# A change to a kernel

A Trainium2 kernel in raw Bass for eight cores. Each change is traced through the code before it is run; then its result is given, and at the end why.

## The inputs

From the reference program:

~~~python
kernel_name = 'mk_hybrid_d1_jaxref_r4_8f8ef9'
~~~

The reference program's inputs, by name, type and shape, before any split over the cores:

~~~text
L0_attn_a_x: float32 [8, 1024, 256]
L0_attn_a_wq: float32 [256, 256]
L0_attn_a_wk: float32 [256, 256]
L0_attn_a_wv: float32 [256, 256]
L0_attn_a_wo: float32 [256, 256]
L0_attn_a_wg1: float32 [256, 128]
L0_attn_a_wg2: float32 [128, 256]
L0_attn_a_norm_w: float32 [256]
L0_attn_b_Wq: float32 [256, 256]
L0_attn_b_bq: float32 [256]
L0_attn_b_Wk: float32 [256, 256]
L0_attn_b_bk: float32 [256]
L0_attn_b_Wv: float32 [256, 256]
L0_attn_b_bv: float32 [256]
L0_attn_b_Wo: float32 [256, 256]
L0_attn_b_bo: float32 [256]
L0_ffn_w_gate: float32 [704, 256]
L0_ffn_w_up: float32 [704, 256]
L0_ffn_w_down: float32 [256, 704]
~~~

## The kernel

This version passes the check below. Parts that the changes do not touch are left out, as marked.

~~~python
import numpy as np
from contextlib import ExitStack
import concourse.bass as bass
from concourse import mybir
F32 = mybir.dt.float32
BF16 = mybir.dt.bfloat16
I32 = mybir.dt.int32
ALU = mybir.AluOpType
ACT = mybir.ActivationFunctionType
AX = mybir.AxisListType
P = 128
D = 256
KD = D // P
INNER = 704
# ... lines 15 to 55 left out
def spread(ap, n):
    return ap.unsqueeze(2).to_broadcast([P, n, FP4_BLOCK])
class Quantiser:
    def __init__(self, nc, done, q):
        self.nc, self.done, self.q = nc, done, q
# ... lines 61 to 79 left out
    def divide(self, dve, j):
        q, p = self.q, j % 2
        dve.wait_ge(self.done[q.name + "_inv"], j + 1)
        self.nc.vector.tensor_tensor(blocks(q.data[:, p, :]), blocks(q.data[:, p, :]),
                                     spread(q.inv[:, p, :], q.n), ALU.mult).then_inc(self.done[q.name + "_normed"], 1)
# ... lines 85 to 89 left out
    def roundings(self, dve, j):
        q, p = self.q, j % 2
        dve.wait_ge(self.done[q.name + "_power"], j + 1)
        self.nc.vector.tensor_scalar(q.magic[:, p, :], q.magic[:, p, :], 1.0, ROUND, ALU.max,
                                     ALU.mult).then_inc(self.done[q.name + "_magic"], 1)
    def round_all(self, pool, j):
# ... lines 96 to 100 left out
        self.nc.gpsimd.tensor_tensor(q.data[:, p, :], q.data[:, p, :], q.magic[:, p, :],
                                     ALU.subtract).then_inc(self.done[q.name + "_rounded"], 1)
    def rescale(self, dve, j):
# ... lines 104 to 107 left out
        self.nc.vector.tensor_tensor(blocks(q.out[:, p, :]), blocks(q.data[:, p, :]),
                                     spread(q.scale[:, p, :], q.n), ALU.mult).then_inc(self.done[q.name + "q"], 1)
# ... lines 110 to 113 left out
class Front:
# ... lines 115 to 117 left out
        self.done, self.b = Sems(nc, ctx, tag), buffers
# ... lines 119 to 122 left out
        p, done = j % 2, self.done
# ... lines 124 to 129 left out
        p, done, rstd = j % 2, self.done, self.b["rstd"]
# ... lines 131 to 136 left out
    def normalise(self, dve, j):
        p, done = j % 2, self.done
# ... lines 139 to 141 left out
        self.nc.vector.tensor_scalar(self.b["xn"][:, p, :], self.x[:, j, :], self.b["mv"][:, p, 0:1],
                                     self.b["rstd"][:, p, :], ALU.subtract, ALU.mult).then_inc(done["xn"], 1)
# ... lines 144 to 147 left out
def in_slots(slot, first, end, unroll=2):
    for t in range(first, end):
        slot(t, t % unroll)
def ffn_phase(nc, mem, tag, tiles, weights, front, attention=None, stores=(), stored=None):
# ... lines 152 to 158 stand in the diff
        def sb(name, shape, dt=F32):
            return ctx.enter_context(nc.sbuf_tensor(f"{tag}_{name}", shape, dt))
        def ps(name, shape, dt=F32):
            return ctx.enter_context(nc.psum_tensor(f"{tag}_{name}", shape, dt))
        def there(j):
            return 0 <= j < tiles
        ident, minus_half = mem["ident"], mem["minus_half"]
        wgT, wuT, wdT = weights
        xq = front.b["xq"]
        xqT = sb("xqT", [P, 2, KD, P])
        silu = sb("silu", [P, 2, INNER])
        h = sb("h", [P, 2, INNER])
        hscale = sb("hscale", [P, 2, HB])
        hinv = sb("hinv", [P, 2, HB])
# ... lines 173 to 186 stand in the diff
        def ahead(j):
# ... lines 188 to 195 stand in the diff
        block = phase.enter_context(nc.Block())
        @block.sync
# ... lines 198 to 206 stand in the diff
            if stores:
                sp.wait_ge(stored, 16 * len(stores))
        @block.vector
        def _(dve):
            V = nc.vector
            def gated(j, p):
                dve.wait_ge(done["silu"], j + 1)
# ... lines 214 to 221 stand in the diff
                dve.wait_ge(done["p_stats"], c + 1)
                if c >= 2:
                    dve.wait_ge(done["p_xn"], c - 1)
                V.bn_aggr(proj.mv[:, c % 2, :], proj.stats[:, :]).then_inc(done["p_moments"], 1)
            def project_normalise(c):
# ... lines 227 to 229 left out
                V.tensor_scalar(proj.xn[:, c % 2, :], x[:, c, :], proj.mv[:, c % 2, 0:1], proj.rstd[:, c % 2, :],
                                ALU.subtract, ALU.mult).then_inc(done["p_xn"], 1)
            def project_bias(c):
                dve.wait_ge(done["p_qk_out"], c + 1)
                V.tensor_tensor(proj.qk[:, c % 2, :], proj.qk[:, c % 2, :], proj.w["bias"][:, 0:2 * D],
                                ALU.add).then_inc(done["p_qk"], 1)
# ... lines 236 to 260 stand in the diff
                if ahead(t + 3):
                    front.normalise(dve, t + 3)
                for n in range(STAGES):
# ... lines 264 to 281 left out
                    if proj and n == 5 and t >= ROPE_TAIL and there(t - ROPE_LAG):
                        dve.wait_ge(done["p_cosq"], t - ROPE_LAG + 1)
# ... lines 284 to 286 left out
                    if n == 4:
                        if there(t - 1):
                            H.rescale(dve, t - 1)
                        if ahead(t + 2):
# ... lines 291 to 296 stand in the diff
            G = nc.gpsimd
            def project_deviation(c):
                pool.wait_ge(done["p_moments"], c + 1)
                G.tensor_scalar(proj.rstd[:, c % 2, :], proj.mv[:, c % 2, 1:2], EPS, None,
                                ALU.add).then_inc(done["p_var_eps"], 1)
                pool.wait_ge(done["p_var_eps"], c + 1)
                G.tensor_tensor(proj.rstd[:, c % 2, :], proj.rstd[:, c % 2, :], minus_half[:, :],
                                ALU.pow).then_inc(done["p_rstd"], 1)
            def project_rope(c):
# ... lines 306 to 318 stand in the diff
                pool.wait_ge(done["p_sinq"], c + 1)
                G.tensor_tensor(proj.cosq[:, c % 2, :], proj.cosq[:, c % 2, :], proj.sinq[:, :],
                                ALU.add).then_inc(done["p_roped"], 1)
            def project_values(c):
                pool.wait_ge(done["p_v_out"], c + 1)
                G.tensor_tensor(
                    attention["V"][:, c, 0:HEADS_B * VW].rearrange("p (h n) -> p h n", n=VW)[:, :, 0:DH],
                    proj.v[:, :].rearrange("p (h d) -> p h d", d=DH),
                    proj.w["bias"][:, 2 * D:3 * D].rearrange("p (h d) -> p h d", d=DH),
# ... lines 328 to 335 stand in the diff
                if proj and there(t - ROPE_LAG):
                    project_rope(t - ROPE_LAG)
                    if t < ROPE_TAIL:
                        project_rope_sum(t - ROPE_LAG)
# ... lines 340 to 350 left out
        def _(act):
            A = nc.scalar.activation
            def project_turned(c):
# ... lines 354 to 356 left out
                A(proj.xnT[:, :, :], proj.bank_turned(c, "x")[:, 0:KD, :], ACT.Copy).then_inc(done["p_xnT"], 1)
            def project_qk_out(c):
                act.wait_ge(done["p_qk_mm"], c + 1)
                if c >= 2:
                    act.wait_ge(done["p_roped"], c - 1)
                A(proj.qk[:, c % 2, :], proj.bank(c, "qk"), ACT.Copy).then_inc(done["p_qk_out"], 1)
            def project_v_out(c):
                act.wait_ge(done["p_v_mm"], c + 1)
# ... lines 365 to 389 stand in the diff
                    act.wait_ge(done["h_turned"], t)
                    if t - 1 >= 2:
                        act.wait_ge(done["down"], t - 2)
                    A(hqT[:, 1 - p, 0:HK - 1, :], hT_ps[:, 0:HK - 1, :], ACT.Copy)
                    A(hqT[0:tail, 1 - p, HK - 1, :], hT_ps[0:tail, HK - 1, :],
                      ACT.Copy).then_inc(done["hqT"], 1)
                if there(t + 2):
                    act.wait_ge(done["x_turned"], t + 3)
# ... lines 398 to 430 stand in the diff
                    pe.wait_ge(done["p_qk_out"], c)
                for k in range(KD):
                    last = nc.tensor.matmul(proj.bank(c, "qk"), proj.xnT[:, k, :], proj.w["qkv"][:, k, 0:2 * D],
                                            start=k == 0, stop=k == KD - 1)
                last.then_inc(done["p_qk_mm"], 1)
            def project_v(c):
                pe.wait_ge(done["p_v_out"] if proj.alone(c) else done["p_qk_out"], c + (not proj.alone(c)))
# ... lines 438 to 440 left out
                last.then_inc(done["p_v_mm"], 1)
            def project_turn_x(c):
# ... lines 443 to 452 stand in the diff
                for k in range(KD):
                    last = nc.tensor.transpose(proj.bank_turned(c, "x")[:, k, :], proj.xn[:, c % 2, k * P:(k + 1) * P],
                                               ident[:, :])
                last.then_inc(done["p_x_turned"], 1)
            def slot(t, p):
                if there(t + 1):
# ... lines 459 to 472 stand in the diff
                        pe.wait_ge(done["hqT"], t - 1)
                    for k in range(HK):
                        rows = tail if k == HK - 1 else P
# ... lines 476 to 478 left out
                if there(t + 2):
                    pe.wait_ge(done["xq"], t + 3)
                    if t + 2 >= 1:
                        pe.wait_ge(done["xqT"], t + 2)
                    if there(t - 2):
                        pe.wait_ge(done["x"], t - 1)
                    for k in range(KD):
# ... lines 486 to 497 stand in the diff
                    pe.wait_ge(done["hqT"], t)
                    pe.wait_ge(done["xqT"], min(t + 3, tiles))
                    if t - 1 >= 1:
                        pe.wait_ge(done["x"], t - 1)
                    for k in range(HK):
                        rows = tail if k == HK - 1 else P
# ... lines 504 to 509 stand in the diff
        phase.close()
# ... lines 511 to 523 left out
WEIGHT_PIECE = 640
PIECES = {slot: (slot + 1,) for slot in range(-1, 6)}
FIRST_TURN_SLOT = CHUNKS - 1
FFN_HK = -(-INNER // P)
WEIGHT_COLS = 2 * FFN_HK * D + KD * INNER
WEIGHT_PIECES = -(-WEIGHT_COLS // WEIGHT_PIECE)
TURN_GROUPS = {FIRST_TURN_SLOT: ([], [0, 1]), FIRST_TURN_SLOT + 1: ([2, 3], [4, 5]),
               FIRST_TURN_SLOT + 2: ([6, 7], [8])}
def weight_groups(held):
    wgT, wuT, wdT = held
    tail = INNER - (FFN_HK - 1) * P
    groups = []
    for t, wT in enumerate((wgT, wuT)):
        for r in range(0, FFN_HK, 2):
            blocks = [((t * FFN_HK + r + e) * D + k * P, P, tail if r + e == FFN_HK - 1 else P)
                      for k in range(KD) for e in range(2)]
            if r + 2 < FFN_HK:
                copies = [(P, lambda bank: bank.rearrange("p (k n) -> p k n", k=KD), wT[:, :, r * P:(r + 2) * P])]
            else:
                copies = [(P, lambda bank: bank.rearrange("p (k n) -> p k n", k=KD)[:, :, 0:P + tail],
                           wT[:, :, r * P:INNER])]
            groups.append((blocks, copies))
    first = 2 * FFN_HK * D
# ... lines 547 to 554 left out
def gla_phase(nc, mem, tag, tiles, w, loads, lent, held, attention, front):
    x = mem["x"]
    H2 = HEADS_A * P
    with ExitStack() as ctx:
        done = Sems(nc, ctx, tag)
        def sb(name, shape, dt=F32):
            return ctx.enter_context(nc.sbuf_tensor(f"{tag}_{name}", shape, dt))
        def ps(name, shape, dt=F32):
            return ctx.enter_context(nc.psum_tensor(f"{tag}_{name}", shape, dt))
        def there(j):
            return 0 <= j < tiles
        def hands_on(j):
            return j < tiles - 1
        ident, ident_b, minus_half = mem["ident"], mem["ident_b"], mem["minus_half"]
# ... lines 569 to 630 left out
        def piece(n):
            first, end = n * WEIGHT_PIECE, min((n + 1) * WEIGHT_PIECE, WEIGHT_COLS)
# ... lines 633 to 640 left out
        def halves(ap, L):
            return ap.rearrange("p (b a l) -> p b a l", a=2, l=L)
        def products(p, i):
            n = H2 >> i
            at = 2 * H2 - 2 * n
# ... lines 646 to 675 left out
        def _(dve):
# ... lines 677 to 708 left out
            def deltas(j, p, n):
                flat = turn[:, p, :, :].rearrange("p a n -> p (a n)")
                name, before = (("delta1", "theta"), ("delta2", "delta1"), ("delta", "delta2"))[n]
# ... lines 712 to 721 left out
            def query_level(j, p, i):
# ... lines 723 to 727 left out
                L = LEVELS[i - 1]
                dve.wait_ge(done["scores%d" % (i - 1)], j + 1)
                first = product_pairs(p, i - 1)[:, :, 0].unsqueeze(2).to_broadcast([P, H2 // 2 // L, L])
# ... lines 731 to 738 left out
            def take_level(j, p, i):
                L = LEVELS[i]
# ... lines 741 to 897 left out
        def _(pool):
            G = nc.gpsimd
            def key_products(j, p, i):
                pool.wait_ge(done["decay" if i == 1 else "prod%d" % (i - 1)], j + 1)
                pairs = product_pairs(p, i - 1)
# ... lines 903 to 910 left out
            def key_level(j, p, i):
                L = LEVELS[i - 1]
                pool.wait_ge(done["scores%d" % (i - 1)], j + 1)
                second = product_pairs(p, i - 1)[:, :, 1].unsqueeze(2).to_broadcast([P, H2 // 2 // L, L])
                first, first_s = (halves(ap[:, p, :], L)[:, :, 0, :] for ap in (kk, ks))
# ... lines 916 to 989 left out
        def _(act):
            A = nc.scalar.activation
# ... lines 992 to 1074 left out
            def slot(t, p):
# ... lines 1076 to 1079 left out
                before, after = TURN_GROUPS.get(t, ([], []))
# ... lines 1081 to 1109 left out
        def _(pe):
# ... lines 1111 to 1129 left out
            def scores(j, p, i):
                L = LEVELS[i]
# ... lines 1132 to 1202 left out
            def project_output(j, p):
                pe.wait_ge(done["oT"], j + 1)
                pe.wait_ge(done["xnT"], min(j + 5, tiles))
# ... lines 1206 to 1208 left out
            def turn_weights(n):
                if n == 0:
                    pe.wait_ge(done["w_quantised"], WEIGHT_PIECES)
                    pe.wait_ge(done["q0"], tiles)
                if n == 1:
                    pe.wait_ge(done["gate"], tiles)
# ... lines 1215 to 1220 left out
            def slot(t, p):
# ... lines 1222 to 1225 left out
                before, after = TURN_GROUPS.get(t, ([], []))
# ... lines 1227 to 1266 left out
        done.reset()
HEADS_B, DH = 16, 16
# ... lines 1269 to 1287 stand in the diff
PHASE_STARTS = [STEPS.index((ph, 0)) for ph in range(len(PHASES))]
def phase_units(ph):
    qh = PHASES[ph][0]
    return [(i, hh, half) for i in range(HALF_TILES * qh, HALF_TILES * (qh + 1)) for hh in range(GROUP)
            for half in range(qh + 1)]
UNITS = [(ph,) + u for ph in range(len(PHASES)) for u in phase_units(ph)]
UNITS_END = [sum(len(phase_units(p)) for p in range(ph + 1)) for ph in range(len(PHASES))]
LEAD = 3
EARLY_UNITS = UNITS_END[0] + 3 * len(phase_units(1)) // 4
# ... lines 1297 to 1303 left out
def step_cost(m):
    ph, kt = STEPS[m]
    first = max(0, kt * P - PHASES[ph][0] * QHALF)
    return STEP_WEIGHT * GROUP * (2 * (QHALF - first) + P * (kt * P >= PHASES[ph][0] * QHALF))
def schedule():
    u, first, ends = EARLY_UNITS, [], [0]
# ... lines 1310 to 1330 left out
    for m, (ph, s) in enumerate(STEPS):
# ... lines 1332 to 1344 left out
MISC_USES = misc_uses()
def misc_before(use, n):
    at = [u[0:2] for u in MISC_USES].index((use, n))
    return MISC_USES[at - 1][2:] if at else None
class Projection:
    def __init__(self, sb, ps, done, attention):
        self.w, self.done = attention["w"], done
# ... lines 1352 to 1355 left out
        self.xnT = sb("p_xnT", [P, KD, P])
        self.qk = sb("p_qk", [P, 2, 2 * D])
# ... lines 1358 to 1399 stand in the diff
    with ExitStack() as ctx:
        done = Sems(nc, ctx, tag)
        def sb(name, shape, dt=F32):
            return ctx.enter_context(nc.sbuf_tensor(f"{tag}_{name}", shape, dt))
        def ps(name, shape, dt=F32):
            return ctx.enter_context(nc.psum_tensor(f"{tag}_{name}", shape, dt))
        ident, ident_b = mem["ident"], mem["ident_b"]
# ... lines 1407 to 1419 left out
        misc = ps("misc", [P, 512])
# ... lines 1421 to 1432 left out
        def _(sp):
            for ph, (qh, g) in enumerate(PHASES):
                sp.wait_ge(done["max_rows"], ph + 1)
# ... lines 1436 to 1438 left out
        def _(dve):
            VE = nc.vector
            def max_units(units):
                for u in units:
                    ph, i, hh, half = UNITS[u]
# ... lines 1444 to 1447 left out
            def max_end(ph):
# ... lines 1449 to 1458 left out
                VE.tensor_tensor(max_parts[:, 1, :], minus_max[:, :], max_parts[:, 0, :],
                                 ALU.subtract).then_inc(done["max_parts"], 1)
            def divide_half(ph):
                qh, g = PHASES[ph]
                dve.wait_ge(done["OT_turned"], ph + 1)
                turned = misc[:, :].rearrange("p (i h n) -> p i h n", i=4, h=GROUP)
                VE.reciprocal(recip[:, :, :], turned[:, :, :, DH]).then_inc(done["recip"], 1)
                dve.wait_ge(done["recip"], ph + 1)
                VE.tensor_tensor(
# ... lines 1468 to 1470 left out
                    ALU.mult).then_inc(done["att"], 1)
# ... lines 1472 to 1498 left out
            divide_half(len(PHASES) - 1)
            for c in range(HALF_TILES, TILES_B):
# ... lines 1501 to 1507 stand in the diff
                        front.deviation(pool, j)
                    for j in range(front.READY):
                        front.x_rows.round_all(pool, j)
                pool.wait_ge(done["x_sum"], c + 1)
                nc.gpsimd.tensor_tensor(x[:, c, :], x[:, c, :], w["bo"][:, :], ALU.add).then_inc(done["x"], 1)
        @block.scalar
        def _(act):
            A = nc.scalar.activation
            def take_half(ph):
                act.wait_ge(done["weighted"], PHASE_STARTS[ph + 1] if ph + 1 < len(PHASES) else len(STEPS))
                if ph > 0:
                    act.wait_ge(done["OT_turned"], ph)
                A(OT[:, :], OT_ps[:, :], ACT.Copy).then_inc(done["OT"], 1)
            def rows_out(ph):
# ... lines 1522 to 1524 left out
                A(max_rows[:, :], misc_max, ACT.Copy).then_inc(done["max_rows"], 1)
            def turned_out(c):
# ... lines 1527 to 1529 left out
                A(attT[:, c % 2, :, :], turn_bank(c)[:, 0:D].rearrange("p (k t) -> p k t", t=P),
                  ACT.Copy).then_inc(done["attT"], 1)
# ... lines 1532 to 1550 left out
        def _(pe):
# ... lines 1552 to 1559 stand in the diff
                    pe.wait_ge(done["unit_max"], u - UNIT_RING + 1)
                h = PHASES[ph][1] * GROUP + hh
                last = mm(MX[:, u % UNIT_RING, 0:keys], QT[:, PHASES[ph][0], h, at:at + P],
# ... lines 1563 to 1567 left out
            def wait_misc(use, n):
                before = misc_before(use, n)
                if before:
                    pe.wait_ge(done[before[0]], before[1])
            def turn_maxima(ph):
                pe.wait_ge(done["max_parts"], ph + 1)
                wait_misc("max", ph)
                nc.tensor.transpose(misc_max, max_parts[:, :, :].rearrange("p s n -> p (s n)"),
                                    ident_b[:, :]).then_inc(done["max_turned"], 1)
# ... lines 1577 to 1593 left out
            def weigh(m):
# ... lines 1595 to 1600 left out
                for hh in range(GROUP):
                    at = (g * GROUP + hh) * VW
# ... lines 1603 to 1611 left out
            def turn_output(c):
                pe.wait_ge(done["att"], GROUPS * (c // HALF_TILES + 1))
# ... lines 1614 to 1674 left out
def hybrid_block(nc, x_in, out, a, b, f, consts):
    HK = -(-INNER // P)
    tail = INNER - (HK - 1) * P
    with ExitStack() as ctx:
        def sb(name, shape, dt=F32):
            return ctx.enter_context(nc.sbuf_tensor(name, shape, dt))
        def sem(name):
            return ctx.enter_context(nc.semaphore(name))
        x = sb("x_all", [P, BATCH * CHUNKS, D])
        mem = {"x": x, "ident": sb("ident", [P, P]), "ident_b": sb("ident_b", [P, P], BF16),
# ... lines 1685 to 1687 left out
        x_loaded, rows_loaded, ident_loaded = sem("x_loaded"), sem("rows_loaded"), sem("ident_loaded")
        gla_loaded, att_loaded = sem("gla_loaded"), sem("att_loaded")
        masks_loaded, zeroed, stored = sem("masks_loaded"), sem("zeroed"), sem("stored")
# ... lines 1691 to 1696 left out
        att_w = {"qkv": wt("qkv", [P, KD, 3 * D]), "bias": wt("bias", [P, 3 * D]),
                 "cos": wt("cos", [P, TILES_B, DH]), "sin": wt("sin", [P, TILES_B, DH]),
                 "wo": wt("wo", [P, KD, D]), "bo": wt("bo", [P, D]),
                 "mask_q": wt("mask_q", [P, P], BF16), "mask_k": wt("mask_k", [P, P], BF16)}
# ... lines 1701 to 1709 stand in the diff
                          (att_w["bias"][:, n * D:(n + 1) * D], to_all(b[bm]))]
        att_loads += [(att_w["wo"][:], by_rows(b["Wo"])), (att_w["bo"][:], to_all(b["bo"]))]
        fronts = front_buffers(lambda name, shape: sb("front_" + name, shape))
        front1 = Front(nc, ctx, "ffn1", mem, fronts)
        with ExitStack() as first_half:
# ... lines 1715 to 1724 left out
            rows = lent[:, 0:WEIGHT_COLS]
            with nc.Block() as block:
# ... lines 1727 to 1733 left out
                    nc.gpsimd.tensor_copy(mem["ident_b"][:], mem["ident"][:])
                @block.sync
                def _(sp):
                    sp.dma_start(mem["ident"][:], consts["ident"]).then_inc(ident_loaded, 16)
                    sp.dma_start(x[:, :, :], x_in.rearrange("(c p) d -> p c d", p=P)
                                 ).then_inc(x_loaded, 16)
                    for dst, src in gla_loads:
                        sp.dma_start(dst, src).then_inc(gla_loaded, 16)
                    sp.wait_ge(ident_loaded, 16)
                    sp.wait_ge(zeroed, 2)
# ... lines 1744 to 1753 left out
            loads = {"masks": masks_loaded, "score_masks": masks,
                     "later_counts": [(att_loaded, 16 * len(att_loads))], "x": x_loaded, "rows": rows_loaded,
                     "gla": gla_loaded, "gla_count": 16 * len(gla_loads),
                     "level_masks": consts["level_masks"], "later": later,
# ... lines 1758 to 1764 stand in the diff
        ffn_phase(nc, mem, "ffn2", CHUNKS, ffn_w, front2, None,
                  [(out[c * P:(c + 1) * P, :], x[:, c, :]) for c in range(CHUNKS)], stored)
def shape_constants():
    eye = np.eye(P, dtype=np.float32)
    after = np.triu(np.ones((P, P), np.float32), 1) * MASKED
    inv_freq = (1.0 / 10000.0 ** (np.arange(0, DH, 2, dtype=np.float32) / DH)).astype(np.float32)
    angle = (np.arange(SEQ, dtype=np.float32)[:, None] * inv_freq).astype(np.float32).astype(np.float64)
    cos, sin = np.cos(angle), np.sin(angle)
    by_tile = lambda t: np.ascontiguousarray(
        t.reshape(TILES_B, P, DH).transpose(1, 0, 2).astype(np.float32))
    row, col = np.arange(P)[:, None], np.arange(P // 2)
# ... lines 1776 to 1782 left out
        "cos": by_tile(np.repeat(cos, 2, axis=1)),
        "sin": by_tile(np.stack([-sin, sin], axis=-1).reshape(SEQ, DH)),
    }
def kernel(**inputs):
# ... lines 1787 to 1790 left out
    def given(name, array):
        arrays[name] = array
        return nc.dram_tensor(name, array.shape, mybir.dt.from_np(array.dtype), kind="ExternalInput").ap()
    def plain(name):
        return given(name, np.ascontiguousarray(inputs[name]))
    def turned(name):
        return given(name, np.ascontiguousarray(np.asarray(inputs[name]).T))
    tokens = np.asarray(inputs["L0_attn_a_x"])
    x_in = nc.dram_tensor("x", tokens.shape[1:], F32, kind="ExternalInput").ap()
    a = {n: plain("L0_attn_a_" + s) for n, s in (("wq", "wq"), ("wk", "wk"), ("wv", "wv"), ("wo", "wo"),
# ... lines 1801 to 1813 stand in the diff
    hybrid_block(nc, x_in, out, a, b, f, consts)
    result = run_bass_kernel_spmd(nc, [dict(arrays, x=np.ascontiguousarray(tokens[core])) for core in range(CORES)],
                                  core_ids=list(range(CORES)))
    return np.stack([result.results[core]["out"] for core in range(CORES)])
~~~

## The check

Each version is built for the chip and then run in the instruction-level simulator with its race detector on. The run must end, and the outputs must be finite and agree with the reference within bounds. A version can fail by a data race, a semaphore race, a deadlock, NaN or inf, wrong values, a read of memory that it has not written, or a refusal by the build. The simulator fills memory that was never written with NaN and refuses most reads of bytes that still belong to an earlier tile. The race detector takes semaphore waits and drains, with what follows from them, as order. Queue order serves between TensorE's matmuls and transposes, except in the row-tile case below; on another engine it does not order a compute instruction's write after an earlier compute instruction's read, whatever the distance. It also counts as data races, when nothing orders them, two engines on one PSUM bank and 32-partition quadrant, reads included; two matmuls from different row tiles of one tiling mode into one bank and quadrant; and two Pool instructions in which different Q7 cores both read or both write the same 16 partitions, the cores being counted from each operand's start partition. A wait on an engine's compute instruction covers its earlier compute instructions. Most reads of SBUF or PSUM bytes last written under another tensor's name are refused, padding included.

## Change 1, to the kernel above

~~~diff
--- before.py
+++ after.py
@@ -152,7 +152,6 @@
     HB = INNER // FP4_BLOCK
     HK = -(-INNER // P)
     tail = INNER - (HK - 1) * P
-    HALF = INNER // 2
     x = mem["x"]
     with ExitStack() as ctx:
         done = front.done
@@ -173,14 +172,14 @@
         hmagic = sb("hmagic", [P, 2, INNER])
         hq = sb("hq", [P, 2, INNER])
         hqT = sb("hqT", [P, 2, HK, P])
-        gate_ps = ps("gate_ps", [P, 2, 512])
-        up_ps = ps("up_ps", [P, 2, 512])
+        wide_ps = ps("wide_ps", [P, 3, 512])
+        flat_ps = wide_ps[:, :, :].rearrange("p a n -> p (a n)")
+        gate_ps, up_ps = flat_ps[:, 0:INNER], flat_ps[:, INNER:2 * INNER]
+        GATE_PIECES, UP_PIECES = ((0, 512), (512, INNER)), ((0, 1024 - INNER), (1024 - INNER, INNER))
         hT_ps = ps("hT_ps", [P, 8, P])
         shared_ps = ps("shared_ps", [P, 2, D])
         xT_ps = shared_ps[:, 0, :].rearrange("p (k n) -> p k n", k=KD)
         down_ps = shared_ps[:, 1, :]
-        def halves(ap):
-            return ap.rearrange("p (a n) -> p a n", a=2)
         X = front.x_rows
         H = Quantiser(nc, done, Quantised(name="h", made="h", n=HB, data=h, scale=hscale, inv=hinv, magic=hmagic,
                                           out=hq))
@@ -188,8 +187,8 @@
             return front.READY <= j < tiles
         if attention:
             proj = Projection(sb, ps, done, attention)
-            proj.free_banks = [ap[:, a, :] for ap in (gate_ps, up_ps) for a in range(2)]
-            last_slot = tiles + PARTS_LAG + 1
+            proj.free_banks = [wide_ps[:, a, :] for a in range(3)]
+            last_slot = tiles + ROWS_LAG + 1
         else:
             proj, last_slot = None, tiles + 2
         phase = ctx.enter_context(ExitStack())
@@ -198,9 +197,6 @@
         def _(sp):
             if proj:
                 sp.wait_ge(attention["filled"], 2 * 16)
-                parts_out(sp, attention, done["p_part2"], 0)
-                rows_in(sp, attention, 0)
-                parts_out(sp, attention, done["p_part2"], 1)
             for n, (to, source) in enumerate(stores):
                 sp.wait_ge(done["x"], tiles * (n + 1) // len(stores))
                 sp.dma_start(to, source).then_inc(stored, 16)
@@ -214,8 +210,7 @@
                 dve.wait_ge(done["up"], j + 1)
                 if j >= 2:
                     dve.wait_ge(done["hq"], j - 1)
-                V.tensor_tensor(halves(h[:, p, :]), up_ps[:, :, 0:HALF], halves(silu[:, p, :]),
-                                ALU.mult).then_inc(done["h"], 1)
+                V.tensor_tensor(h[:, p, :], up_ps, silu[:, p, :], ALU.mult).then_inc(done["h"], 1)
             def project_stats(c):
                 dve.wait_ge(done["x"], c + 1)
                 V.bn_stats(proj.stats[:, :], x[:, c, :]).then_inc(done["p_stats"], 1)
@@ -236,25 +231,29 @@
             def project_cosines(c):
                 dve.wait_ge(done["p_qk"], c + 1)
                 if c >= 2:
-                    dve.wait_ge(done["p_turned"], c - 1)
-                out, both = (ap[:, c % 2, :].rearrange("p (a d h) -> p a d h", a=2, h=HEADS_B)
-                             for ap in (proj.cosq, proj.qk))
-                V.tensor_tensor(out, both, proj.w["cos"][:, c, :].unsqueeze(1).unsqueeze(3).to_broadcast(
-                    [P, 2, DH, HEADS_B]), ALU.mult).then_inc(done["p_cosq"], 1)
+                    dve.wait_ge(done["p_part0"], c - 1)
+                out, both = (proj.by_head(ap[:, c % 2, :]) for ap in (proj.cosq, proj.qk))
+                V.tensor_tensor(out, both, proj.w["cos"][:, c, :].unsqueeze(1).to_broadcast(
+                    [P, 2 * HEADS_B, DH]), ALU.mult).then_inc(done["p_cosq"], 1)
             def project_rope_sum(c):
                 dve.wait_ge(done["p_sinq"], c + 1)
                 V.tensor_tensor(proj.cosq[:, c % 2, :], proj.cosq[:, c % 2, :], proj.sinq[:, :],
                                 ALU.add).then_inc(done["p_roped"], 1)
             def project_last_part(c):
                 dve.wait_ge(done["p_part1"], c + 1)
-                V.tensor_tensor(proj.part_of(c, 2), proj.rest, proj.part_of(c, 1),
-                                ALU.subtract).then_inc(done["p_part2"], 1)
+                for a in range(2):
+                    last = V.tensor_tensor(proj.last_copy(c, a), proj.left(a), proj.first_copy(c, a, 1),
+                                           ALU.subtract)
+                last.then_inc(done["p_part2"], 1)
             def project_rest(c):
                 dve.wait_ge(done["p_part0"], c + 1)
                 if c >= 1:
                     dve.wait_ge(done["p_part2"], c)
-                V.tensor_tensor(proj.rest, proj.turned, proj.part_of(c, 0),
-                                ALU.subtract).then_inc(done["p_rest"], 1)
+                V.tensor_tensor(proj.by_head(proj.rest[:, :]), proj.by_head(proj.cosq[:, c % 2, :]),
+                                proj.both(c, 0), ALU.subtract).then_inc(done["p_rest"], 1)
+            def project_rows_out(c, n):
+                dve.wait_ge(done["p_rows_turned"], ROW_GROUPS * c + n + 1)
+                V.tensor_copy(proj.rows_of(c, n), proj.rows_bank(c, n)).then_inc(done["p_rows_v"], 1)
             def slot(t, p):
                 if there(t):
                     gated(t, p)
@@ -291,6 +290,10 @@
                             X.rescale(dve, t + 2)
                     if proj and n == 4 and there(t - TURN_LAG):
                         project_normalise(t - TURN_LAG)
+                if proj and t >= ROWS_TAIL and there(t - ROWS_LAG):
+                    for n in range(ROW_GROUPS):
+                        if proj.on_vector(t - ROWS_LAG, n):
+                            project_rows_out(t - ROWS_LAG, n)
             in_slots(slot, front.READY - 4, last_slot)
         @block.gpsimd
         def _(pool):
@@ -306,13 +309,13 @@
                 pool.wait_ge(done["p_qk"], c + 1)
                 if c >= 1:
                     pool.wait_ge(done["p_roped"], c)
-                pairs, out = (ap.rearrange("p (a i e h) -> p a i e h", a=2, i=DH // 2, e=2)
+                pairs, out = (ap.rearrange("p (g i e) -> p g i e", i=DH // 2, e=2)
                               for ap in (proj.qk[:, c % 2, :], proj.sinq[:, :]))
                 for e in range(2):
                     last = G.tensor_tensor(
-                        out[:, :, :, e, :], pairs[:, :, :, 1 - e, :],
+                        out[:, :, :, e], pairs[:, :, :, 1 - e],
                         proj.w["sin"][:, c, :].rearrange("p (i e) -> p i e", e=2)[:, :, e].unsqueeze(1)
-                        .unsqueeze(3).to_broadcast([P, 2, DH // 2, HEADS_B]), ALU.mult)
+                        .to_broadcast([P, 2 * HEADS_B, DH // 2]), ALU.mult)
                 last.then_inc(done["p_sinq"], 1)
             def project_rope_sum(c):
                 pool.wait_ge(done["p_cosq"], c + 1)
@@ -328,8 +331,10 @@
                     ALU.add).then_inc(done["p_v"], 1)
             def project_last_part(c):
                 pool.wait_ge(done["p_part1"], c + 1)
-                G.tensor_tensor(proj.part_of(c, 2), proj.rest, proj.part_of(c, 1),
-                                ALU.subtract).then_inc(done["p_part2"], 1)
+                for a in range(2):
+                    last = G.tensor_tensor(proj.last_copy(c, a), proj.left(a), proj.first_copy(c, a, 1),
+                                           ALU.subtract)
+                last.then_inc(done["p_part2"], 1)
             def slot(t, p):
                 if proj and there(t - TURN_LAG):
                     project_deviation(t - TURN_LAG)
@@ -365,25 +370,36 @@
                 if c >= 1:
                     act.wait_ge(done["p_v"], c)
                 A(proj.v[:, :], proj.bank(c, "v")[:, 0:D], ACT.Copy).then_inc(done["p_v_out"], 1)
+            def copied(ap, a, n):
+                first, end, step = PART_SLOTS[a][n]
+                return ap.unsqueeze(2).to_broadcast([P, HEADS_B, len(range(first, end, step)), DH])
             def project_first_part(c):
-                act.wait_ge(done["p_turned"], c + 1)
-                if c >= 1:
-                    act.wait_ge(done["p_rest"], c)
-                A(proj.turned, proj.bank(c, "parts").rearrange("p (a k t) -> p a k t", a=2, t=P),
-                  ACT.Copy).then_inc(done["p_turned_out"], 1)
-                act.wait_ge(done["p_turned_out"], c + 1)
-                A(proj.part_of(c, 0), proj.turned, ACT.Copy).then_inc(done["p_part0"], 1)
+                act.wait_ge(done["p_roped"], c + 1)
+                if c >= 2:
+                    act.wait_ge(done["p_rows_turned"], ROW_GROUPS * (c - 1))
+                for a in range(2):
+                    last = A(proj.copies(c, a, 0), copied(proj.whole(c, a), a, 0), ACT.Copy)
+                last.then_inc(done["p_part0"], 1)
             def project_second_part(c):
                 act.wait_ge(done["p_rest"], c + 1)
-                A(proj.part_of(c, 1), proj.rest, ACT.Copy).then_inc(done["p_part1"], 1)
+                for a in range(2):
+                    last = A(proj.copies(c, a, 1), copied(proj.left(a), a, 1), ACT.Copy)
+                last.then_inc(done["p_part1"], 1)
+            def project_rows_out(t, n):
+                c = t - ROWS_LAG
+                if not (proj and there(c)) or proj.on_vector(c, n):
+                    return
+                act.wait_ge(done["p_rows_turned"], ROW_GROUPS * c + n + 1)
+                A(proj.rows_of(c, n), proj.rows_bank(c, n), ACT.Copy).then_inc(done["p_rows_s"], 1)
             def slot(t, p):
                 if there(t + 1):
                     act.wait_ge(done["gate"], t + 2)
                     if t + 1 >= 2:
                         act.wait_ge(done["h"], t)
-                    A(halves(silu[:, 1 - p, :]), gate_ps[:, :, 0:HALF], ACT.Silu).then_inc(done["silu"], 1)
+                    A(silu[:, 1 - p, :], gate_ps, ACT.Silu).then_inc(done["silu"], 1)
                 if proj and t >= TAIL_SLOT and there(t - MATMUL_LAG):
                     project_turned(t - MATMUL_LAG)
+                project_rows_out(t, 0)
                 if proj and there(t - PARTS_LAG):
                     project_first_part(t - PARTS_LAG)
                 if there(t - 1):
@@ -398,33 +414,41 @@
                     if t + 2 >= 2:
                         act.wait_ge(done["up"], t + 1)
                     A(xqT[:, p, :, :], xT_ps, ACT.Copy).then_inc(done["xqT"], 1)
+                project_rows_out(t, 1)
                 if proj and t < TAIL_SLOT and there(t - MATMUL_LAG):
                     project_turned(t - MATMUL_LAG)
+                project_rows_out(t, 2)
                 if proj and there(t - PARTS_LAG):
                     project_second_part(t - PARTS_LAG)
                 if proj and there(t - MATMUL_LAG):
                     project_qk_out(t - MATMUL_LAG)
+                project_rows_out(t, 3)
                 if proj and there(t - MATMUL_LAG):
                     project_v_out(t - MATMUL_LAG)
             in_slots(slot, front.READY - 4, last_slot)
         @block.tensor
         def _(pe):
-            def project(out, wT, p, a):
+            def project(out, wT, p, piece):
+                n = slice(*piece)
                 for k in range(KD):
-                    last = nc.tensor.matmul(out[:, a, 0:HALF], xqT[:, p, k, :],
-                                            wT[:, k, a * HALF:(a + 1) * HALF], start=k == 0,
+                    last = nc.tensor.matmul(out[:, n], xqT[:, p, k, :], wT[:, k, n], start=k == 0,
                                             stop=k == KD - 1)
                 return last
-            def project_turn_parts(c):
-                pe.wait_ge(done["p_roped"], c + 1)
-                if not proj.alone(c):
-                    pe.wait_ge(done["p_v_out"], min(c + PARTS_LAG - MATMUL_LAG, proj.shared_tiles))
-                if c >= 1:
-                    pe.wait_ge(done["p_turned_out"], c)
-                for n in range(4):
-                    last = nc.tensor.transpose(proj.bank_turned(c, "parts")[:, n, :],
-                                               proj.cosq[:, c % 2, n * P:(n + 1) * P], ident[:, :])
-                last.then_inc(done["p_turned"], 1)
+            def project_turn_rows(t, n):
+                c = t - ROWS_LAG
+                if not (proj and there(c)):
+                    return
+                pe.wait_ge(done["p_part2"], c + 1)
+                if proj.on_vector(c, n):
+                    pe.wait_ge(done["h"], tiles)
+                    pe.wait_ge(done["silu"], tiles)
+                if proj.emptied(c, n) > 0:
+                    pe.wait_ge(done["p_rows_v" if proj.on_vector(c, n) else "p_rows_s"], proj.emptied(c, n))
+                a, first = n // 2, n % 2 * HEADS_ROWS
+                for e in range(HEADS_ROWS):
+                    last = nc.tensor.transpose(proj.rows_bank(c, n)[:, e, :], proj.parts[
+                        :, c % 2, a, first + e, :, :].rearrange("p s d -> p (s d)"), mem["ident_b"][:, :])
+                last.then_inc(done["p_rows_turned"], 1)
             def project_qk(c):
                 pe.wait_ge(done["p_xnT"], c + 1)
                 if proj.alone(c):
@@ -443,10 +467,8 @@
                 pe.wait_ge(done["p_xn"], c + 1)
                 if proj.alone(c):
                     pe.wait_ge(done["p_xnT"], c)
-                elif 1 <= c < PARTS_LAG - MATMUL_LAG:
+                elif c >= 1:
                     pe.wait_ge(done["p_v_out"], c)
-                elif c >= 1:
-                    pe.wait_ge(done["p_turned_out"], c - (PARTS_LAG - MATMUL_LAG) + 1)
                 if proj.alone(c):
                     pe.wait_ge(done["silu"], tiles)
                     pe.wait_ge(done["h"], tiles)
@@ -459,14 +481,13 @@
                     pe.wait_ge(done["xqT"], t + 2)
                     if t + 1 >= 1:
                         pe.wait_ge(done["silu"], t + 1)
-                    for a in range(2):
-                        last = project(gate_ps, wgT, 1 - p, a)
+                    for piece in GATE_PIECES:
+                        last = project(gate_ps, wgT, 1 - p, piece)
                     last.then_inc(done["gate"], 1)
                     if t + 1 >= 1:
                         pe.wait_ge(done["h"], t + 1)
-                    project(up_ps, wuT, 1 - p, 0)
-                if proj and t < TAIL_SLOT and there(t - PARTS_LAG):
-                    project_turn_parts(t - PARTS_LAG)
+                    project(up_ps, wuT, 1 - p, UP_PIECES[0])
+                project_turn_rows(t, 0)
                 if there(t - 1):
                     pe.wait_ge(done["hq"], t)
                     if t - 1 >= 1:
@@ -486,12 +507,12 @@
                         last = nc.tensor.transpose(xT_ps[:, k, :], xq[:, p, k * P:(k + 1) * P],
                                                    ident[:, :])
                     last.then_inc(done["x_turned"], 1)
+                project_turn_rows(t, 1)
                 if proj and there(t - MATMUL_LAG):
                     project_turn_x(t - MATMUL_LAG)
                 if there(t + 1):
-                    project(up_ps, wuT, 1 - p, 1).then_inc(done["up"], 1)
-                if proj and t >= TAIL_SLOT and there(t - PARTS_LAG):
-                    project_turn_parts(t - PARTS_LAG)
+                    project(up_ps, wuT, 1 - p, UP_PIECES[1]).then_inc(done["up"], 1)
+                project_turn_rows(t, 2)
                 if proj and there(t - MATMUL_LAG):
                     project_qk(t - MATMUL_LAG)
                 if there(t - 1):
@@ -504,6 +525,7 @@
                         last = nc.tensor.matmul(down_ps, hqT[0:rows, 1 - p, k, :],
                                                 wdT[0:rows, k, :], start=k == 0, stop=k == HK - 1)
                     last.then_inc(done["down"], 1)
+                project_turn_rows(t, 3)
                 if proj and there(t - MATMUL_LAG):
                     project_v(t - MATMUL_LAG)
             in_slots(slot, front.READY - 4, last_slot)
@@ -1269,19 +1291,22 @@
 TILES_B = 8
 SEQ = TILES_B * P
 HALF_TILES = TILES_B // 2
-PARTS_Q = ((0, 3), (0, 2), (0, 1))
-PARTS_K = ((0, 1), (0, 1), (0, 1), (1, 2), (1, 2), (2, 3))
-ROWS = 6 * DH
+SLOTS = 6
+ROWS = SLOTS * DH
+PART_SLOTS = (((0, 6, 2), (1, 4, 2), (5, 6, 1)), ((3, 6, 1), (1, 3, 1), (0, 1, 1)))
+SHARED_SLOTS = (4, 1)
+HEADS_ROWS = 8
+ROW_GROUPS = 2 * HEADS_B // HEADS_ROWS
 SCALE_B = DH ** -0.5
 GROUP = 4
 GROUPS = HEADS_B // GROUP
 QHALF = 512
 VW = DH + 1
 VCOLS = 32
-TURN_LAG, MATMUL_LAG, ROPE_LAG, PARTS_LAG = 3, 4, 5, 6
+TURN_LAG, MATMUL_LAG, ROPE_LAG, PARTS_LAG, ROWS_LAG = 3, 4, 5, 6, 7
 TAIL_SLOT = TILES_B + 1
 ROPE_TAIL, PART_TAIL = TILES_B, TILES_B
-ROW_LOADS = 16 * (len(PARTS_Q) + len(PARTS_K))
+ROWS_TAIL = TAIL_SLOT
 SCORE_RING, UNIT_RING = 3, 3
 PHASES = [(qh, g) for qh in range(2) for g in range(GROUPS)]
 STEPS = [(ph, kt) for ph, (qh, _) in enumerate(PHASES) for kt in range(HALF_TILES * (qh + 1))]
@@ -1358,42 +1383,53 @@
         self.cosq = sb("p_cosq", [P, 2, 2 * D])
         self.sinq = sb("p_sinq", [P, 2 * D])
         self.v = sb("p_v", [P, D])
-        self.turned = sb("p_turned", [P, 2, KD, P])[:]
-        self.rest = sb("p_rest", [P, 2, KD, P])[:]
-        self.part = attention["part"]
+        self.rest = sb("p_rest", [P, 2 * D])
+        self.parts = sb("p_parts", [P, 2, 2, HEADS_B, SLOTS, DH], BF16)
+        self.rows = (attention["QT"], attention["KT"])
         self.misc = ps("p_misc", [P, 512])
+        self.row_bank = ps("p_rows", [P, 512])
         self.free_banks = ()
         self.shared_tiles = TILES_B - MATMUL_LAG
     def alone(self, c):
         return c >= self.shared_tiles
     def bank(self, c, use):
         if self.alone(c):
-            return self.free_banks[("x", "qk", "v", "parts").index(use)]
-        return self.misc[:, :]
+            return {"x": self.free_banks[0][:, 0:D], "v": self.free_banks[0][:, D:2 * D],
+                    "qk": self.free_banks[1]}[use]
+        return self.misc[:, :] if use == "qk" else self.misc[:, 0:D]
     def bank_turned(self, c, use):
         return self.bank(c, use).rearrange("p (n t) -> p n t", t=P)
-    def part_of(self, c, n):
-        at = c % HALF_TILES * P
-        return self.part[:, c // HALF_TILES, :, n, :, at:at + P]
-def parts_out(engine, attention, part_ready, half):
-    engine.wait_ge(part_ready, HALF_TILES * (half + 1))
-    engine.dma_start(attention["spread"][:, :, :, :, half * QHALF:(half + 1) * QHALF].rearrange(
-        "a s (k d) h t -> (d h) (a s k) t", k=KD),
-        attention["part"][:, half].rearrange("p a s k t -> p (a s k) t")
-        ).then_inc(attention["parts_out"], 16)
-def rows_in(engine, attention, half):
-    tokens = slice(half * QHALF, (half + 1) * QHALF)
-    spread = attention["spread"]
-    engine.wait_ge(attention["parts_out"], 16 * (half + 1))
-    for a, dst, parts in ((0, attention["QT"][:, half], PARTS_Q),
-                          (1, attention["KT"][:, :, tokens], PARTS_K)):
-        row = 0
-        for first, end in parts:
-            rows = (end - first) * DH
-            engine.dma_start(dst[row:row + rows],
-                             spread[a, first:end, :, :, tokens].rearrange("s d h t -> (s d) h t")
-                             ).then_inc(attention["rows_in"][half], 16)
-            row += rows
+    def by_head(self, ap):
+        return ap.rearrange("p (g d) -> p g d", d=DH)
+    def whole(self, c, a):
+        return self.by_head(self.cosq[:, c % 2, a * D:(a + 1) * D])
+    def left(self, a):
+        return self.by_head(self.rest[:, a * D:(a + 1) * D])
+    def copies(self, c, a, n):
+        first, end, step = PART_SLOTS[a][n]
+        return self.parts[:, c % 2, a, :, first:end:step, :]
+    def both(self, c, n):
+        return self.parts[:, c % 2, :, :, SHARED_SLOTS[n], :].rearrange("p a h d -> p (a h) d")
+    def first_copy(self, c, a, n):
+        return self.parts[:, c % 2, a, :, SHARED_SLOTS[n], :]
+    def last_copy(self, c, a):
+        return self.parts[:, c % 2, a, :, PART_SLOTS[a][2][0], :]
+    def on_vector(self, c, n):
+        return c + ROWS_LAG >= ROWS_TAIL and n % 2 == 1
+    def emptied(self, c, n):
+        mine = self.on_vector(c, n)
+        return sum(self.on_vector(e, m) == mine for e in range(c + 1) for m in range(ROW_GROUPS)
+                   if (e, m) < (c, n))
+    def rows_bank(self, c, n):
+        bank = self.free_banks[2] if self.on_vector(c, n) else self.row_bank[:, :]
+        return bank[0:ROWS, :].bitcast(BF16).rearrange("p (h t) -> p h t", t=P)
+    def rows_of(self, c, n):
+        a, first = n // 2, n % 2 * HEADS_ROWS
+        heads = slice(first, first + HEADS_ROWS)
+        if a == 0:
+            at = c % HALF_TILES * P
+            return self.rows[0][0:ROWS, c // HALF_TILES, heads, at:at + P]
+        return self.rows[1][0:ROWS, heads, c * P:(c + 1) * P]
 def attention_phase(nc, mem, tag, attention, front):
     x = mem["x"]
     w, QT, KT, V = (attention[n] for n in ("w", "QT", "KT", "V"))
@@ -1501,7 +1537,6 @@
                 add_output(c)
         @block.gpsimd
         def _(pool):
-            rows_in(pool, attention, 1)
             for c in range(TILES_B):
                 if c == HALF_TILES:
                     for j in range(front.READY):
@@ -1552,8 +1587,6 @@
             mm = nc.tensor.matmul
             def max_unit(u):
                 ph, i, hh, half = UNITS[u]
-                if ph % GROUPS == 0:
-                    pe.wait_ge(attention["rows_in"][PHASES[ph][0]], ROW_LOADS)
                 keys, masked = unit_keys(i, half)
                 at, k_first = i % HALF_TILES * P, half * QHALF
                 if u >= UNIT_RING:
@@ -1701,9 +1734,7 @@
         attention = {"w": att_w, "QT": sb("att_QT", [P, 2, HEADS_B, QHALF], BF16),
                      "KT": sb("att_KT", [P, HEADS_B, SEQ], BF16),
                      "V": sb("att_V", [P, TILES_B, (HEADS_B - 1) * VW + VCOLS]),
-                     "rows_in": [sem("att_rows_in_%d" % half) for half in range(2)], "parts_out": sem("att_parts_out"),
-                     "filled": sem("att_filled"),
-                     "spread": nc.dram_tensor("att_spread", (2, 3, DH, HEADS_B, SEQ), BF16, kind="Internal").ap()}
+                     "filled": sem("att_filled")}
         att_loads = [(att_w[n][:], consts[n]) for n in ("cos", "sin")]
         for n, (wm, bm) in enumerate((("Wq", "bq"), ("Wk", "bk"), ("Wv", "bv"))):
             att_loads += [(att_w["qkv"][:, :, n * D:(n + 1) * D], by_rows(b[wm])),
@@ -1758,7 +1789,6 @@
                      "fills": [consts["fills"][n:n + 1, :].to_broadcast([P - ROWS, HEADS_B * SEQ // 2])
                                for n in range(2)]}
             gla_phase(nc, mem, "gla", BATCH * CHUNKS, w, loads, lent, ffn_w, attention, front1)
-        attention["part"] = sb("att_part", [P, 2, 2, 3, KD, QHALF], BF16)
         ffn_phase(nc, mem, "ffn1", CHUNKS, ffn_w, front1, attention)
         front2 = Front(nc, ctx, "ffn2", mem, fronts)
         attention_phase(nc, mem, "att", attention, front2)
@@ -1801,13 +1831,8 @@
                                                   ("wg1", "wg1"), ("wg2", "wg2"))}
     a["norm"] = given("norm_by_feature", np.ascontiguousarray(
         np.asarray(inputs["L0_attn_a_norm_w"]).reshape(KD, P).T))
-    b = {n: turned("L0_attn_b_" + n) for n in ("Wv", "Wo")}
-    b.update({n: plain("L0_attn_b_" + n) for n in ("bv", "bo")})
-    by_feature = np.arange(D).reshape(HEADS_B, DH).T.reshape(-1)
-    for n in ("q", "k"):
-        b["W" + n] = given(f"W{n}_by_feature", np.ascontiguousarray(
-            np.asarray(inputs["L0_attn_b_W" + n])[by_feature].T))
-        b["b" + n] = given(f"b{n}_by_feature", np.asarray(inputs["L0_attn_b_b" + n])[by_feature])
+    b = {n: turned("L0_attn_b_" + n) for n in ("Wq", "Wk", "Wv", "Wo")}
+    b.update({n: plain("L0_attn_b_" + n) for n in ("bq", "bk", "bv", "bo")})
     f = {n: plain("L0_ffn_w_" + n) for n in ("gate", "up", "down")}
     consts = {n: given("const_" + n, t) for n, t in shape_constants().items()}
     out = nc.dram_tensor("out", x_in.shape, F32, kind="ExternalOutput").ap()
~~~

### Trace

1. The hunks in order.
 - Lines 152 to 173: `HALF` and `halves` go. `gate_ps` and `up_ps`, formerly two banks each, become slices of one `wide_ps` of three banks (columns 0:704 and 704:1408), with `GATE_PIECES` and `UP_PIECES`.
 - Lines 188 to 198: `free_banks` becomes the three banks, `last_slot` uses `ROWS_LAG`, and the DRAM round trip leaves `sync`.
 - Vector: `gated` reads flat; cosines wait on `p_part0`; the last part and rest use `parts`; `project_rows_out` is new.
 - Pool: rope is by head and the last part has two pieces.
 - Scalar: the first and second parts broadcast into slots; `silu` reads flat; rows are copied out.
 - PE: `project` by piece; `project_turn_rows` replaces `project_turn_parts`; the wait in `project_turn_x` changes.
 - Constants, `Projection` accessors, the attention waits on `rows_in`, the removal of `spread`/`att_part`, and plain Wq/Wk/bq/bk inputs.

2. PSUM space and pieces. `wide_ps` takes 3 banks, `hT_ps` 8·128·4 = 4 KiB takes 2, `shared_ps` 1, `p_misc` 1 and `p_rows` 1: 8 in total, which fits.
 Gate piece (0,512) is bank 0; (512,704) is bank 1, columns 0 to 191. Up starts at flat 704: piece (0,320) is flat 704 to 1023, bank 1 columns 192 to 511; piece (320,704) is flat 1024 to 1407, bank 2 columns 0 to 383.
 No matmul crosses a bank, so the one-bank rule holds. Bank 1, however, now belongs to both gate and up.

3. Do the accumulation flags of the two users of bank 1 collide? Each `project` issues k=0 with `start` and k=1 right after, in one column range. The gate group in bank 1 is closed before up's group opens. A `start` clears written bits but not data, so finished sums stay. Values survive.

4. Can Scalar read bank 1 while PE writes it? In slot t PE runs
 `for piece in GATE_PIECES:` ... `last.then_inc(done["gate"], 1)`, then `pe.wait_ge(done["h"], t + 1)` if t+1 >= 1, then `project(up_ps, wuT, 1 - p, UP_PIECES[0])`.
 Scalar runs `act.wait_ge(done["gate"], t + 2)` and `A(silu[:, 1 - p, :], gate_ps, ACT.Silu)`, which reads flat 0 to 703, thus bank 1 columns 0 to 191.
 - Tile 0 (t = -1): there is no `h` wait at all. Gate reaches 1, Scalar starts the Silu, and PE goes straight on to write bank 1 columns 192 to 511.
 - Tile 1 (t = 0): PE waits for `h` >= 1, which is tile 0's product. Silu of tile 1 waits for gate 2. Nothing PE waits for follows Silu of tile 1.
 - Tile 4 (t = 3): PE has `h` >= 4, made from tile 3; Silu of tile 4 needs gate 5. Again unordered.
 - Tile 7 (t = 6): `h` >= 7 covers tile 6 only. Same.
 Both touch all 128 partitions. The Trainium skill's PSUM page says any two engines on one bank and quadrant collide, disjoint columns included. The check counts that as a data race. Before the change gate and up had separate banks, so the missing wait was harmless.

5. Does Vector meet the same bank? `gated(t)` reads `up_ps`, banks 1 and 2, after `silu` >= t+1 and `up` >= t+1. PE in slot t writes gate of tile t+1 after only `xqT` >= t+2 and `silu` >= t+1.
 For t = 0: `silu` = 1 lets PE write gate tile 1 into bank 1, columns 0 to 191, while Vector reads up tile 0 from columns 192 to 511. Could `xqT` >= 2 imply `h` >= 1? Scalar produces that copy in slot t-1 from `x_turned`, which follows `xq` of tile 1. The rescale of tiles that `ahead` admits stands at `n == 4` of slot t-1, before `gated(t)` in slot t, so it cannot cover it. The `h` wait stands only after the gate matmuls. A second unordered pair.

6. The tail's reuse of bank 0: "x" is its first 256 columns, "v" the second 256. `project_turn_x(c)` for c >= 4 waits `p_xn` c+1, `p_xnT` c, `silu` and `h`. For c >= 5 `project_v_out(c-1)` is Scalar's read of bank 0 in the previous slot, after `p_xnT` of c-1. Is there a wait of PE covering it? For c = 5 the printed waits of `project_turn_x` do not. The row turns before it wait on `p_part2` and the row counters, of older tiles. Lines left out within slots may matter, so this one stays possible; it comes after slot -1 in any case.

7. Part order. Query slots are h,m,h,m,h,l from `((0,6,2),(1,4,2),(5,6,1))`; key slots l,m,m,h,h,h. Products: hl, mm, hm, mh, hh, lh, the same six as before. `SHARED_SLOTS` 4 is h on both sides and 1 is m on both. Widths: 6·16 = 96 rows, which matches `ROWS`. Closed.

8. `project_turn_rows`: in [128, 96] bf16, out [96,128] bf16 in `bitcast(BF16)`, 8 heads · 128 = 1024 elements, one bank. The transposes have an even count and aligned starts, so each element lands at its own address by the PSUM page. `ident_b` is bf16 like the input. Legal.

9. Is `cosq` overwritten while `project_rest` still reads it? Cosines of c wait `p_part0` >= c-1, which covers Scalar's read only; rest of c-2 is Vector's own earlier read. Cosines also wait `p_qk` >= c+1, whose bias add waited `p_qk_out` c+1, and Scalar issued that after `project_second_part(c-2)` had waited `p_rest` >= c-1. Ordered through Scalar.

10. Space and removed waits. `p_parts` is 2·2·16·6·16·2 = 12 KiB; the departing `att_part` was 24 KiB. The removed `rows_in` waits concerned DMAs that no longer exist; QT and KT are now written by engines in the earlier block. No refusal shows up here.

11. Weighing. Steps 4 and 5 give unordered accesses by two engines to bank 1, and the one of step 4 stands in the first projected tile, where PE has no wait between gate and up. No schedule orders it. Step 6 is possible and later. No build fault was found, and values stay right in order. The forecast is a data race by PSUM bank conflict, first between Silu's read of `gate_ps` and PE's write of `UP_PIECES[0]`.

Verdict before the run: it fails with a data race (chance of passing: 3 in 100).

### Result

The version failed with a data race.

~~~text
PsumBankConflict: PSUM bank conflict (core 0): Activation READ(ffn1_wide_ps) and the earlier PE WRITE(ffn1_wide_ps) both use PSUM bank 1, partitions 0-31, and nothing orders them: the earlier instruction is PE instruction #556 and engine Activation is only synchronized with PE instructions through #554.
Prior Instruction I-3756 :  PE Matmult out=[dt.float32@ffn1_wide_ps_set+704:[[1536, 128], [1, 320]]] in=[dt.float32@wuT_set+704:[[1408, 128], [1, 320]], dt.float32@ffn1_xqT_set+128:[[512, 128], [1, 128]]] start_tensor_calc=False stop_tensor_calc=True tile_size=(128, 128) tile_position=(0, 0) 
Current Instruction I-3512 : ACT Activation wait:S[ffn1_gate]>=1 out=[dt.float32@ffn1_silu_set:[[1408, 128], [1, 704]]] in=[dt.float32@ffn1_wide_ps_set:[[1536, 128], [1, 704]], 0, 1, 0] func=ActivationFunctionType.Silu  update:S[ffn1_silu]++1
~~~

## Trying a fix

Step 4 found it. I-3756 is PE #556, up's k=1 matmul for columns 0:320; I-3512 is tile 0's Silu, whose `ffn1_gate` >= 1 covers only #554. Repairs: PE waits for Silu before up, `h` before gate's bank 1 piece (step 5), and `p_v_out` before tail x turns (step 6).

~~~diff
--- before.py
+++ after.py
@@ -466,7 +466,5 @@
             def project_turn_x(c):
                 pe.wait_ge(done["p_xn"], c + 1)
-                if proj.alone(c):
-                    pe.wait_ge(done["p_xnT"], c)
-                elif c >= 1:
+                if c >= 1:
                     pe.wait_ge(done["p_v_out"], c)
                 if proj.alone(c):
@@ -482,9 +480,9 @@
                     if t + 1 >= 1:
                         pe.wait_ge(done["silu"], t + 1)
-                    for piece in GATE_PIECES:
-                        last = project(gate_ps, wgT, 1 - p, piece)
-                    last.then_inc(done["gate"], 1)
+                    project(gate_ps, wgT, 1 - p, GATE_PIECES[0])
                     if t + 1 >= 1:
                         pe.wait_ge(done["h"], t + 1)
+                    project(gate_ps, wgT, 1 - p, GATE_PIECES[1]).then_inc(done["gate"], 1)
+                    pe.wait_ge(done["silu"], t + 2)
                     project(up_ps, wuT, 1 - p, UP_PIECES[0])
                 project_turn_rows(t, 0)
~~~

Bank 1 now passes from gate to Silu, up, `h` and the next gate. Silu of tile t+1 needs only gate t+2 and `h` t, so the new waits close no printed cycle. In the tail, `p_v_out` >= c belongs to the previous slot and covers the copy of v out of bank 0, and the earlier `p_xnT` too. The three-bank layout stays. The remaining risk is a left-out Scalar or Vector wait, or a fault in the new row turns that the early stop hid. Chance of passing: 82 in 100.

The patched version passed the check.

The run confirms the step 4 pair is ordered; the patched version was not run on a chip. The patch cures the fault and keeps the three-bank layout. It gives up PE's overlap of up's first piece with Silu, and of gate's second piece with Vector's product. The step 6 wait rests partly on left-out lines, and no run tested it or the `h` move alone. For c = 4 it is stricter than bank 0 needs.

## Why change 1 failed

The Trainium skill's PSUM page decides: two engines on one bank and quadrant collide, disjoint columns included. On a chip the overlap raises `PSUM_COLLISION`, ends with status 1004 and can corrupt the read. The chip case is not run here.

Before the change `gate_ps` and `up_ps` had two banks each, so a reader of one and a writer of the other were never in the same bank.

The trace in hindsight. The forecast was right, and by the real cause. Step 4 decided it: the exact pair, tile and bank of the message.

Step 5's second pair, gate of tile 1 against Vector's read of up tile 0 in bank 1, is sound but was never reported. The patched version orders it by waiting for `h` before gate's second piece.

Step 6 leaned on left-out lines. Its pair, x of tile 5 against Scalar's v read in bank 0, is likely real and was never reported either. The patched version orders it by `p_v_out`.

One pair went unnamed: Silu of tile 1 reads bank 1 with no order against Vector's read of up tile 0. The moved `h` wait closes it too, since gate's count now follows that product.

To carry over. When two PSUM outputs are packed so that they share a bank, recheck, by bank and 32-partition quadrant, every pair of engines that write or read either one. Waits that sufficed for separate banks, such as a wait on the previous tile's product, need not order a reader of one output against the writer of the other.
